# A change to a kernel

A Trainium2 kernel in raw Bass. Each change is traced through the code before it is run; then its result is given, and at the end why.

## The inputs

From the reference program:

~~~python
kernel_name = 'mk_gnn_resnorm_d1_gnn_r8_304728'
_drawn_inputs = setup_inputs
def setup_inputs(seed: int=0):
    np.random.seed(seed)
    _w = jnp.asarray
    def _rec_inputs():
        import jax
        import jax.numpy as jnp
        _gk = jax.random.key(seed)
        x = -0.000202 + 1 * jax.random.normal(jax.random.fold_in(_gk, 1), (12500, 64), jnp.float32)
        src = jax.random.randint(jax.random.fold_in(_gk, 2), (400000,), 0, 12500, jnp.int32)
        dst = jax.random.randint(jax.random.fold_in(_gk, 3), (400000,), 0, 12500, jnp.int32)
        _o = jnp.argsort(dst, stable=True)
        src = src[_o]
        dst = dst[_o]
        edge_attr_16 = 0.000196303 + 1.00016 * jax.random.normal(jax.random.fold_in(_gk, 11), (400000, 16), jnp.float32)
        return (x, src, dst, edge_attr_16)
    x, src, dst, edge_attr_16 = _rec_inputs()
    def _L0_gnn_setup():
        import jax, jax.numpy as jnp
        import numpy as np
        N_NODES = 12500
        N_EDGES = 200000
        HIDDEN = 64
        EDGE_DIM = 16
        key = jax.random.key(seed)
        ks = jax.random.split(key, 9)
        x = jax.random.normal(ks[0], (N_NODES, HIDDEN), dtype=jnp.float32)
        edge_index = jax.random.randint(ks[1], (2, N_EDGES), 0, N_NODES, dtype=jnp.int32)
        edge_attr = jax.random.normal(ks[2], (N_EDGES, EDGE_DIM), dtype=jnp.float32)
        s1 = 1.0 / np.sqrt(HIDDEN * 2 + EDGE_DIM)
        s2 = 1.0 / np.sqrt(HIDDEN)
        s3 = 1.0 / np.sqrt(HIDDEN * 2)
        W1 = jax.random.uniform(ks[3], (HIDDEN * 2 + EDGE_DIM, HIDDEN), jnp.float32, -s1, s1)
        b1 = jax.random.uniform(ks[4], (HIDDEN,), jnp.float32, -s1, s1)
        W2 = jax.random.uniform(ks[5], (HIDDEN, HIDDEN), jnp.float32, -s2, s2)
        b2 = jax.random.uniform(ks[6], (HIDDEN,), jnp.float32, -s2, s2)
        W3 = jax.random.uniform(ks[7], (HIDDEN * 2, HIDDEN), jnp.float32, -s3, s3)
        b3 = jax.random.uniform(ks[8], (HIDDEN,), jnp.float32, -s3, s3)
        return {'x': x, 'edge_index': edge_index, 'edge_attr': edge_attr, 'W1': W1, 'b1': b1, 'W2': W2, 'b2': b2, 'W3': W3, 'b3': b3}
    _L0_gnn_all = _L0_gnn_setup()
    _L0_gnn_in = {k: v for k, v in _L0_gnn_all.items() if k in ('W1', 'b1', 'W2', 'b2', 'W3', 'b3')}
    del _L0_gnn_all
    return {'x': x, 'src': src, 'dst': dst, 'edge_attr_16': edge_attr_16, 'L0_gnn_W1': _L0_gnn_in['W1'], 'L0_gnn_b1': _L0_gnn_in['b1'], 'L0_gnn_W2': _L0_gnn_in['W2'], 'L0_gnn_b2': _L0_gnn_in['b2'], 'L0_gnn_W3': _L0_gnn_in['W3'], 'L0_gnn_b3': _L0_gnn_in['b3']}
def setup_inputs(seed=0):
    import zlib
    import numpy as np
    out = dict(_drawn_inputs(seed))
    spreads = {}
    factors = {}
    for name, (base, spread) in spreads.items():
        noise = np.random.default_rng([zlib.crc32(name.encode()), seed]).standard_normal(out[name].shape)
        drawn = base * np.exp(spread * noise) if base else spread * noise
        out[name] = jnp.asarray(drawn.astype(out[name].dtype))
    for name, factor in factors.items():
        out[name] = (out[name] * factor).astype(out[name].dtype)
    return out
~~~

## The kernel

This version passes the check below. Parts that the changes do not touch are left out, as marked.

~~~python
import concourse.bass as bass
import concourse.mybir as mybir
from contextlib import ExitStack
def gnn_layer(nc, x, src, dst, edge_attr, W1, b1, W2, b2, W3, b3, out):
    F32, I32, F32R = mybir.dt.float32, mybir.dt.int32, mybir.dt.float32r
    ALU, ACT, AX = mybir.AluOpType, mybir.ActivationFunctionType, mybir.AxisListType
    P = 128
    N, H = x.shape
    E, D = edge_attr.shape
    T = 8
    HT = T // 2
    G = P * T
    FULL = E // G
    TT = (E - FULL * G) // P
    assert 0 < TT < T and E == FULL * G + TT * P and 2 * H == P and T * D == P
    NG = FULL + 1
# ... lines 17 to 22 stand in the diff
    N0 = (NT - 1) * P
    NREM = N - N0
    EPS = 1e-5
    C = HT * P
    B = 24
    BODIES = FULL // B
    S = 12
    CH = 8
    RING = 3
    NW = 6
    LEAD = 4
    CHUNKS = FULL // CH
    assert B % S == 0 and B == CH * RING and B % NW == 0 and FULL - CHUNKS * CH < CH - 1 and FULL > BODIES * B
    LT = B * G * N // (E * P)
    LN = LT * P
    PER_GROUP = LN // B
# ... lines 39 to 83 stand in the diff
            return ctx.enter_context(nc.sbuf_tensor(name, shape, dt))
        def pb(name, banks=()):
            return ctx.enter_context(nc.psum_tensor(name, [P, *banks, C], F32))
        def sem(name):
            return ctx.enter_context(nc.semaphore(name))
        node_d = nc.dram_tensor("node_terms", [NPAD, 2 * H], F32, kind="Internal").ap()
        sums = sb("sums", [P, NPAD])
        parts = sb("parts", [P, PARTS, NT, H], F32R)
        edge_in = sb("edge_in", [P, S, T, P])
        src_i = sb("src_i", [P, RING, CH, T], I32)
# ... lines 94 to 99 left out
        ident = sb("ident", [P, P])
        iota = sb("iota", [P, P])
        ones = sb("ones", [P, P])
# ... lines 103 to 108 left out
        w3a = sb("w3a", [P, H])
# ... lines 110 to 121 left out
        flags_i = sb("flags_i", [2, 1], I32)
        tail_dst = sb("tail_dst", [P, TT], I32)
        tail_ends = sb("tail_ends", [P, 2, TT])
        ends = sb("ends", [P, Q + 1])
# ... lines 126 to 137 stand in the diff
        msg = sb("msg", [P, HT, 2, H])
        beyond = sb("beyond", [P, 4, T])
        every = sb("every", [P, H])
        pair = sb("pair", [P, 2, 2, H])
        lot_T = sb("lot_T", [P, LN])
        y = sb("y", [P, T, H])
        term = sb("term", [P, T, H])
# ... lines 145 to 148 left out
        done_mark = sb("done_mark", [1, 1])
        in_ps = pb("in_ps", (2,))
# ... lines 151 to 160 stand in the diff
        s_w = sem("weights_loaded")
        s_chk = sem("check_step")
# ... lines 163 to 172 left out
        s_src = [sem(f"src_loaded{q}") for q in range(RING)]
        s_dst = [sem(f"dst_loaded{q}") for q in range(RING)]
        s_ea = [sem(f"ea_loaded{q}") for q in range(RING)]
# ... lines 176 to 179 left out
        s_xg = [sem(f"x_gathered{s}") for s in range(S)]
# ... lines 181 to 196 left out
        s_added = sem("window_added")
        s_find = sem("find_step")
        s_diag = sem("key_diag_made")
        s_keys = sem("keys_spread")
        s_rowsT = sem("rows_T_made")
        s_round = sem("round_done")
        s_picked = sem("rows_picked")
        s_row = sem("picked_tile_made")
# ... lines 205 to 227 left out
        lots, final = Lot("lot"), Lot("final")
        s_sums = sem("sums_complete")
        block = ctx.enter_context(nc.Block())
        ANY = 2
# ... lines 232 to 255 left out
        def done(k, v):
            return k * B + (v + 1)
        def ring(v):
            return v // CH % RING, v % CH
        def loaded(k, v):
            return k * 16 + 16 * (v // B + 1)
        @block.sync
        def _(sp):
# ... lines 264 to 302 left out
            def load_window(g, w):
                at = sp.value_load(base_i[0:1, bass.ds(g, 1)], min_val=0, max_val=LASTW)
# ... lines 305 to 347 left out
            with sp.Else():
                for q in range(RING):
                    sp.wait_ge(s_src[q], 16)
# ... lines 351 to 353 left out
                def load_any(g):
                    sp.dma_start(src_i[:, 0, 0, :], src_v[g]).then_inc(a_load, 16)
# ... lines 356 to 363 left out
                sp.dma_start(src_i[:, 0, 0, 0:TT], src_t).then_inc(a_load, 16)
# ... lines 365 to 368 left out
            first = LOTS * LT
            sp.dma_start(y[:, 0:LAST_T - 1, :], x[first * P:N0, :].rearrange("(k p) f -> p k f", p=P)).then_inc(final.x, 16)
            sp.dma_start(y[0:NREM, LAST_T - 1, :], x[N0:N, :]).then_inc(final.x, 16)
            sp.dma_start(term[:, :, :], node_v[:, first:NT, H:2 * H]).then_inc(final.term, 16)
            sp.wait_ge(final.norm, 1)
            sp.dma_start(out[first * P:N0, :].rearrange("(k p) f -> p k f", p=P), y[:, 0:LAST_T - 1, :]).then_inc(final.out, 16)
            sp.dma_start(out[N0:N, :], y[0:NREM, LAST_T - 1, :]).then_inc(final.out, 16)
            sp.wait_ge(final.out, 32)
        @block.gpsimd
        def _(pool):
            nc.gpsimd.memset(ident[:], 0.0).then_inc(s_ident, 1)
            pool.wait_ge(s_ident, 1)
            nc.gpsimd.affine_select(out=ident[:], in_=ident[:], compare_op=ALU.not_equal, fill=1.0, base=0,
                                    pattern=[[-1, P]], channel_multiplier=1).then_inc(s_ident, 1)
            nc.gpsimd.iota(iota[:], pattern=[[1, P]], base=0, channel_multiplier=0,
# ... lines 384 to 390 stand in the diff
            def gather(indices, to_slot, tiles, arrived):
                for t in range(tiles):
                    pool.indirect_dma_start(
                        out=edge_in[:, to_slot, t, XS], out_offset=None, in_=x[:, :],
                        in_offset=bass.IndirectOffsetOnAxis(ap=indices[:, t:t + 1], axis=0),
                    ).then_inc(arrived, 16)
            def fill(k, v, tiles):
                q, column_of = ring(v)
                if column_of == 0:
                    pool.wait_ge(s_src[q], loaded(k, v))
                    pool.nop(nofuse=True)
                gather(src_i[:, q, column_of, :], v % S, tiles, s_xg[v % S])
            for g in range(S):
# ... lines 404 to 406 left out
            with pool.If(general == 0):
                def refill(k, v, tiles):
# ... lines 409 to 419 stand in the diff
                gather(src_i[:, ring(FULL)[0], FULL % CH, :], FULL % S, TT, s_xg[FULL % S])
            with pool.Else():
                def gather_both(tiles):
                    gather(src_i[:, 0, 0, :], SRC, tiles, a_gath[SRC])
# ... lines 424 to 431 left out
        def _(act):
# ... lines 433 to 436 left out
            for a in range(2):
                half = slice(a * H, a * H + H)
# ... lines 439 to 451 left out
            nc.scalar.copy(sums[:, NPAD // 2:NPAD], zero_col[:, :].to_broadcast([P, NPAD - NPAD // 2])).then_inc(s_clear, 1)
            def place_ea(k, v, tail=False):
                q, column_of = ring(v)
                act.wait_ge(s_ea[q], loaded(k, v))
                if tail:
                    act.wait_ge(s_tail_ea, 16)
                nc.scalar.copy(edge_in[:, v % S, :, EA],
                               ea[:, q, column_of, :].rearrange("p (t d) -> p t d", d=D)).then_inc(s_eac, 1)
            def copy_inputs(k, v):
                act.wait_ge(s_in_T, done(k, v))
                nc.scalar.copy(in_T[:, :, :], in_ps[:, :, :]).then_inc(s_in_c, 1)
            def first_silu(k, v):
                act.wait_ge(s_z1, done(k, v))
                nc.scalar.activation(h_T[:, :], z1_ps[:, :], ACT.Silu, bias=b1_col[:, :]).then_inc(s_h, 1)
            def second_silu(k, v):
                act.wait_ge(s_biased, done(k, v))
                nc.scalar.activation(z2_ps[:, :], z2_ps[:, :], ACT.Silu, bias=zero_col[:, :]).then_inc(s_msg, 1)
            act.wait_ge(s_flag, 1)
            general = act.value_load(flags_i[0:1, 0:1], min_val=0, max_val=1)
            late = act.value_load(flags_i[1:2, 0:1], min_val=0, max_val=1)
# ... lines 472 to 492 stand in the diff
                if with_lot and u == LOT_STD:
                    deviation(lots, k - 1, LT)
            def redo(first):
                with act.Fori(0, LOTS) as b:
                    act.wait_ge(s_sums, 1)
                    read_lot(b + first, b)
                    update(lots, b + first, LT)
                    deviation(lots, b + first, LT)
            with act.If(general == 0):
                for g in range(LEAD):
                    place_ea(0, g)
                copy_inputs(0, 0)
# ... lines 505 to 517 stand in the diff
                def any_group(g, loaded_to, tiles):
                    act.wait_ge(a_load, loaded_to)
                    nc.scalar.copy(edge_in[:, SRC, 0:tiles, EA],
# ... lines 521 to 533 left out
        def _(dve):
# ... lines 535 to 543 left out
            nc.vector.memset(w_node[:, :, :, :], 0.0)
            nc.vector.memset(b_node[:, :, :], 0.0)
# ... lines 546 to 552 stand in the diff
            nc.vector.tensor_reduce(lo[:, :], dst_g[:, :, :], AX.X, ALU.min)
            step_of(nc.vector.tensor_scalar(base_g[:, :], dst_g[:, :, 0], float(LASTW), None, ALU.min))
            dve.wait_ge(s_ident, 2)
            for q in range(Q):
                last = nc.vector.tensor_scalar(base_diag[:, q, :], ident[:, :], base_g[:, q:q + 1], None, ALU.mult)
            step_of(last)
            dve.wait_ge(s_const, 4)
            nc.vector.tensor_copy(agg_ps[:, IOTA], iota[:, OH])
# ... lines 561 to 590 left out
            for n, (a, b) in enumerate(BANKS):
                first, second = (parts[:, i, a:b, :] for i in range(PARTS))
# ... lines 593 to 606 left out
            def prepare(k, v, tail=False):
                q, column_of = ring(v)
                dve.wait_ge(s_dst[q], loaded(k, v))
                if tail:
                    dve.wait_ge(s_tail_dst, 16 * 2)
                nc.vector.tensor_scalar(dst_rel[:, v % 2, :], dst_i[:, q, column_of, :], base_bc[:, bass.ds(k * B + v, 1)], None,
                                        ALU.subtract).then_inc(s_rel, 1)
                dve.wait_ge(s_rel, done(k, v))
                nc.vector.tensor_scalar(beyond[:, v % 4, :], dst_rel[:, v % 2, :], dst_rel[:, v % 2, 0:1], None, ALU.is_gt)
                nc.vector.tensor_tensor(
                    edge_in[:, v % S, :, OH], agg_ps[:, IOTA].unsqueeze(1).to_broadcast([P, T, WIN]),
                    dst_rel[:, v % 2, :].unsqueeze(2).to_broadcast([P, T, WIN]), ALU.is_equal).then_inc(s_oh, 1)
# ... lines 619 to 622 left out
            def add_bias(k, v):
                dve.wait_ge(s_z2, done(k, v))
                z2 = z2_ps[:, :].rearrange("p (k f) -> p k f", f=H)
                nc.vector.tensor_add(z2, z2, b2_rep[:, :].unsqueeze(1).to_broadcast([P, T, H])).then_inc(s_biased, 1)
            def pair_messages(k, v, tail=False):
                dve.wait_ge(s_msg, done(k, v))
                if tail:
                    for tile in range(TT, T):
                        at = tile % HT * P + tile // HT * H
                        ins = nc.vector.memset(z2_ps[:, at:at + H], 0.0)
                    ins.then_inc(s_cut, 1)
                    dve.wait_ge(s_cut, 1)
                nc.vector.tensor_reduce(every[:, :], z2_ps[:, :].rearrange("p (k f) -> p f k", f=H),
                                        AX.X, ALU.add).then_inc(s_every, 1)
                dve.wait_ge(s_every, done(k, v))
                messages = z2_ps[:, :].rearrange("p (c a f) -> p c a f", a=2, f=H)
                nc.vector.tensor_mul(messages, messages,
                                     beyond[:, v % 4, :].rearrange("p (a c) -> p c a", a=2).unsqueeze(3).to_broadcast([P, HT, 2, H])
                                     ).then_inc(s_masked, 1)
                dve.wait_ge(s_masked, done(k, v))
                nc.vector.tensor_reduce(pair[:, v % 2, 1, :], z2_ps[:, :].rearrange("p (k f) -> p f k", f=H),
                                        AX.X, ALU.add).then_inc(s_other, 1)
                dve.wait_ge(s_other, done(k, v))
                nc.vector.tensor_sub(pair[:, v % 2, 0, :], every[:, :], pair[:, v % 2, 1, :]).then_inc(s_pair, 1)
            def add_messages(k, v):
                at = window_start(k * B + v)
# ... lines 649 to 708 stand in the diff
                nc.vector.tensor_add(y[:, 0:m, :], y[:, 0:m, :], term[:, 0:m, :]).then_inc(of.res, 1)
                dve.wait_ge(of.res, n + 1)
                nc.vector.tensor_reduce(total[:, 0:m], y[:, 0:m, :], AX.X, ALU.add).then_inc(of.tot, 1)
            def squares(of, n, m):
                dve.wait_ge(of.tot, n + 1)
                nc.vector.scalar_tensor_tensor(out=y[:, 0:m, :], in0=total[:, 0:m].unsqueeze(2).to_broadcast([P, m, H]),
                                               scalar=-1.0 / H, in1=y[:, 0:m, :], op0=ALU.mult, op1=ALU.add).then_inc(of.cen, 1)
                dve.wait_ge(of.cen, n + 1)
                nc.vector.tensor_mul(term[:, 0:m, :], y[:, 0:m, :], y[:, 0:m, :]).then_inc(of.sq, 1)
            def variance(of, n, m):
                dve.wait_ge(of.sq, n + 1)
                nc.vector.tensor_reduce(var[:, 0:m], term[:, 0:m, :], AX.X, ALU.add).then_inc(of.sqr, 1)
                dve.wait_ge(of.sqr, n + 1)
                nc.vector.tensor_scalar(var[:, 0:m], var[:, 0:m], 1.0 / H, EPS, ALU.mult, ALU.add).then_inc(of.var, 1)
            def normalise(of, n, m):
                dve.wait_ge(of.std, n + 1)
                nc.vector.reciprocal(rstd[:, 0:m], rstd[:, 0:m]).then_inc(of.rstd, 1)
# ... lines 726 to 739 stand in the diff
                    squares(lots, k - 1, LT)
                if with_lot and u == LOT_SQ + 1:
# ... lines 742 to 759 stand in the diff
                    normalise(lots, b + first, LT)
            with dve.If(general == 0):
                for g in range(LEAD):
# ... lines 763 to 779 stand in the diff
                with dve.If(late == 1):
                    redo(LOTS)
            with dve.Else():
                any_tiles = edge_in[:, ANY, :, :]
                def any_group(g, loaded_to, tiles):
# ... lines 785 to 795 left out
                    with dve.Fori(0, NT) as k:
                        dve.wait_ge(a_rel, g * (NT + 1) + k + 1)
                        nc.vector.tensor_tensor(
                            any_tiles, iota[:, :].unsqueeze(1).to_broadcast([P, T, P]),
                            dst_rel[:, 0, :].unsqueeze(2).to_broadcast([P, T, P]), ALU.is_equal).then_inc(a_oh, 1)
                        dve.wait_ge(a_oh, g * NT + k + 1)
                        nc.vector.tensor_scalar(dst_rel[:, 0, :], dst_rel[:, 0, :], float(-P), None,
                                                ALU.add).then_inc(a_rel, 1)
                        dve.wait_ge(a_agg, g * NT + k + 1)
                        window = sums[H:P, bass.ds(k * P, P)]
                        nc.vector.tensor_add(window, window, agg_ps[H:P, 0:P]).then_inc(a_added, 1)
                for s in range(S):
                    dve.wait_ge(s_xg[s], 16 * tiles_of(s))
                nc.vector.memset(edge_in[:, SRC:DST + 1, :, :], 0.0).then_inc(a_clear, 1)
                with dve.Fori(0, FULL) as g:
                    any_group(g, g * 48 + 48, T)
                any_group(FULL, FULL * 48 + 48, TT)
# ... lines 813 to 819 stand in the diff
            normalise(final, 0, LAST_T)
        @block.tensor
        def _(pe):
            pe.wait_ge(s_ident, 2)
            pe.wait_ge(s_chk, 2)
            nc.tensor.matmul(z1_ps[:, 0:Q * P], ones[:, :], base_diag[:, :, :].rearrange("p q c -> p (q c)"),
                             start=True, stop=True).then_inc(s_base, 1)
            pe.wait_ge(s_chk, 9 + 3 * (Q + 1))
            nc.tensor.transpose(z2_ps[0:2, 0:P], outside[:, :], ident[:, :]).then_inc(s_out_T, 1)
            pe.wait_ge(s_x, 16 * 2)
            pe.wait_ge(s_w, 16 * n_weights)
            for n in range(len(BANKS) + 1):
                if n < len(BANKS):
# ... lines 833 to 835 left out
                    for j in range((b - a) // 2):
                        last = nc.tensor.transpose(in_ps[:, n % 2, j * P:(j + 1) * P],
                                                   xs[:, a + 2 * j:a + 2 * j + 2, :].rearrange("p k f -> p (k f)"), ident[:, :])
                    last.then_inc(s_xT, 1)
                if n:
# ... lines 841 to 844 left out
                    for j in range((b - a) // 2):
                        last = nc.tensor.matmul(pick_ps[(n - 1) % 2][:, j * 2 * P:(j + 1) * 2 * P],
                                                in_T[:, (n - 1) % 2, j * P:(j + 1) * P],
                                                w_node[:, :, :, :].rearrange("p a b f -> p (a b f)"), start=True, stop=True)
                    last.then_inc(s_node, 1)
            pe.wait_ge(s_nodec, len(BANKS))
            pe.wait_ge(s_flag, 1)
            def transpose_tiles(s):
                for t in range(T):
                    last = nc.tensor.transpose(in_ps[:, t // HT, t % HT * P:(t % HT + 1) * P],
                                               edge_in[:, s, t, :], ident[:, :])
                return last
            def transpose_inputs(k, v):
# ... lines 858 to 866 stand in the diff
                pe.wait_ge(s_in_c, done(k, v))
                nc.tensor.matmul(z1_ps[0:H, :], w_in[:, v % NW, :], in_T[:, 0, :], start=True, stop=True)
                nc.tensor.matmul(z1_ps[H:P, :], w_in[:, v % NW, :], in_T[:, 1, :], start=True, stop=True).then_inc(s_z1, 1)
            def by_edges():
                for c in range(HT):
                    last = nc.tensor.matmul(z2_ps[:, c * P:(c + 1) * P], h_T[:, c * P:(c + 1) * P], w2_bd[:, :],
                                            start=True, stop=True)
                return last
# ... lines 875 to 884 stand in the diff
                for i, tile in ((0, 0), (1, TT - 1 if tail else T - 1)):
# ... lines 886 to 953 stand in the diff
                def any_group(g, gathered):
                    pe.wait_ge(a_eac, g + 1)
                    for ends, w in ((SRC, w_in[:, 0, :]), (DST, w_dst[:, :])):
# ... lines 957 to 959 left out
                        for half in range(2):
                            last = nc.tensor.matmul(z1_ps[half * H:(half + 1) * H, :], w, in_T[:, half, :],
                                                    start=(ends == SRC), stop=(ends == DST))
                    last.then_inc(a_z1, 1)
# ... lines 964 to 967 left out
                    with pe.Fori(0, NT) as k:
                        pe.wait_ge(a_oh, g * NT + k + 1)
                        for t in range(T):
                            last = nc.tensor.matmul(agg_ps[H:P, 0:P], msg[:, t % HT, t // HT, :], edge_in[:, ANY, t, :],
                                                    start=(t == 0), stop=(t == T - 1))
                        last.then_inc(a_agg, 1)
                with pe.Fori(0, FULL) as g:
                    any_group(g, g * (16 * T) + 16 * T)
# ... lines 976 to 982 stand in the diff
    import concourse.bacc as _bacc
    from concourse import mybir as _mybir
# ... lines 985 to 987 left out
    for name in _INS:
        a = _np.ascontiguousarray(inputs[name])
        arrays[f"in_{name}_dram"] = a
        args.append(nc.dram_tensor(f"in_{name}_dram", a.shape, _mybir.dt.from_np(a.dtype), kind="ExternalInput").ap())
# ... lines 992 to 995 left out
~~~

## The check

Each version is built for the chip and then run in the instruction-level simulator with its race detector on. The run must end, and the outputs must be finite and agree with the reference within bounds. A version can fail by a data race, a semaphore race, a deadlock, NaN or inf, wrong values, a read of memory that it has not written, or a refusal by the build. The simulator fills memory that was never written with NaN and refuses most reads of bytes that still belong to an earlier tile.

## Change 1, to the kernel above

~~~diff
--- before.py
+++ after.py
@@ -17,6 +17,7 @@
     WIN = P - H - D
     LASTW = N - WIN
     IOTA, KEYS = slice(WIN, 2 * WIN), slice(2 * WIN, 2 * WIN + P)
+    UPD = slice(KEYS.stop, HT * P)
     OH, XS, EA = slice(0, WIN), slice(WIN, WIN + H), slice(WIN + H, P)
     NT = -(-N // P)
     NPAD = NT * P
@@ -39,45 +40,57 @@
     LOTS = BODIES - 1
     LAST_T = NT - LOTS * LT
     SETTLED = 4
-    LOT_READ, LOT_SUM, LOT_ZC, LOT_SILU, LOT_MEAN, LOT_SQ, LOT_STD, LOT_NORM, LOT_STORE = 8, 9, 10, 11, 12, 13, 14, 15, 17
-    assert LN % B == 0 and LAST_T == T and LT < T and SETTLED <= LOT_READ
+    LOT_READ, LOT_SUM, LOT_SILU, LOT_MEAN, LOT_SQ, LOT_STD, LOT_NORM, LOT_STORE = 8, (9, 10), 11, 12, 13, 14, 15, 17
+    LH = LT // 2
+    assert LN % B == 0 and LT % 2 == 0 and LAST_T == T and LT < T and SETTLED <= LOT_READ
     QF = FULL // P
     QR = FULL - QF * P
     Q = QF + 1
     PER_BODY = 21
     PICKED = T - 1
     PARTS = 2
-    HOTS = 3
+    ROW_SETS, HOTS = 3, 4
     HB = C // H
     ROUNDS = 2
+    PICK_BANKS = 3
     PLACES = ROUNDS * HB
     SETS = -(-NT // PLACES)
-    PLACE_MASK = P * (PLACES - 1)
     PIECES = [(r, c) for r in range(ROUNDS) for c in range(SETS) if c * PLACES + r * HB < NT]
     NP = len(PIECES)
-    assert P * PLACES * (1 << (SETS - 1).bit_length()) > NPAD and PER_BODY % HOTS == 0
+    FIRST = 3
+    ROW_MASK, PLACE_SHIFT = P - 1, (PLACES - 1).bit_length()
+    PLACE_MASK = P * (PLACES - 1)
+    SET_MASK = P * ((1 << (SETS - 1).bit_length()) - 1)
+    assert 1 << PLACE_SHIFT == PLACES and (SET_MASK + P) * PLACES > NPAD and SETS * P <= 1024
     def spot(piece):
-        return piece * B // (PER_BODY * NP)
-    KEY_MASK = sum(P * PLACES << i for i in range((SETS - 1).bit_length())) + P - 1
-    BEGUN = [spot(i * NP) for i in range(PER_BODY)]
-    HALF = [spot(i * NP + sum(r == 0 for r, _ in PIECES) - 1) for i in range(PER_BODY)]
-    ENDED = [spot(i * NP + NP - 1) for i in range(PER_BODY)]
-    TARGET = [e + 4 for e in ENDED]
-    assert len(set(BEGUN)) == len(set(t % B for t in TARGET)) == PER_BODY and max(TARGET) < B + S
-    FIRST_PICK, BODY_OF = min(TARGET), {t % B: i for i, t in enumerate(TARGET)}
+        return FIRST + piece * B // (PER_BODY * NP)
+    def ended(n, r):
+        return n * NP + max(j for j, (of, _) in enumerate(PIECES) if of == r)
+    PICKS = 0
+    while spot(ended(PICKS, ROUNDS - 1)) + LEAD + 1 < FULL:
+        PICKS += 1
+    BEGUN = [spot(n * NP) for n in range(PICKS)]
+    TARGET = [spot(ended(n, ROUNDS - 1)) + LEAD + 1 for n in range(PICKS)]
+    PICK_OF = {g: n for n, g in enumerate(TARGET)}
+    assert len(set(BEGUN)) == len(PICK_OF) == PICKS and all(e - NP * (ROW_SETS - 1) < n * NP for n in range(PICKS)
+                                                            for e in [ended(n, ROUNDS - 1)])
+    KEYS_IN, ROWS_IN, DIAG_IN = ({b - back: n for n, b in enumerate(BEGUN)} for back in (2, 2, 3))
+    HALF_STEP = PER_BODY * NP // (2 * B)
+    def read_in(n, r):
+        e = ended(n, r)
+        return spot(e) - (e < HALF_STEP or spot(e - HALF_STEP) < spot(e))
+    READ_IN = {}
+    for n in range(PICKS):
+        for r in range(ROUNDS):
+            READ_IN.setdefault(read_in(n, r), []).append((n, r))
     def picked(g):
-        i = BODY_OF.get(g % B)
-        return i is not None and 0 <= (g - TARGET[i]) // B < BODIES
+        return g in PICK_OF
     def tiles_of(g):
         return TT if g == FULL else T - picked(g)
     def rows_landed(k, v):
         def upto(g):
             return sum(tiles_of(h) for h in range(g % S, g + 1, S))
-        if isinstance(k, int):
-            return 16 * upto(k * B + v)
-        each = upto(2 * B + v) - upto(B + v)
-        assert all(upto(q * B + v) == upto(B + v) + (q - 1) * each for q in range(1, BODIES) if q * B + v < FULL)
-        return k * (16 * each) + 16 * (upto(B + v) - each)
+        return 16 * upto(k * B + v)
     ctx = ExitStack()
     with ctx:
         def sb(name, shape, dt=F32):
@@ -126,12 +139,13 @@
         ends_all = sb("ends_all", [P, 1])
         key_of = sb("key_of", [P, SETS])
         place_of = sb("place_of", [P, PLACES])
-        find_i = sb("find_i", [P, 2], I32)
-        find = sb("find", [P, 2])
-        key_diag = sb("key_diag", [P, P])
+        find_i = sb("find_i", [P, 3, CH], I32)
+        find = sb("find", [P, 2, CH])
+        ones_r = sb("ones_r", [P, P], F32R)
+        key_diag = sb("key_diag", [P, P], F32R)
         hot_place = [sb("hot_place0", [P, HOTS, HB]), sb("hot_place1", [P, HOTS, HB], I32)]
         kept = sb("kept", [P, HB, H])
-        rows_T = sb("rows_T", [P, HOTS, SETS, P], F32R)
+        rows_T = sb("rows_T", [P, ROW_SETS, SETS, P], F32R)
         dst_rel = sb("dst_rel", [P, 2, T])
         in_T = sb("in_T", [P, 2, C])
         h_T = sb("h_T", [P, C])
@@ -151,10 +165,10 @@
         z1_ps = pb("z1_ps")
         z2_ps = pb("z2_ps")
         agg_ps = pb("agg_ps")
-        pick_ps = [pb("pick_ps0"), pb("pick_ps1")]
-        upd_ps = pb("upd_ps")
+        pick_ps = [pb(f"pick_ps{i}") for i in range(PICK_BANKS)]
         s_zeroed = sem("zeroed")
         s_ident = sem("ident_made")
+        s_ones = sem("ones_made")
         s_const = sem("iotas_made")
         s_dst_g = sem("dst_g_loaded")
         s_x = sem("x_loaded")
@@ -384,7 +398,7 @@
                            allow_small_or_imprecise_dtypes=True).then_inc(s_const, 1)
             nc.gpsimd.iota(early[:], pattern=[[P * PER_GROUP, Q]], base=-PER_GROUP * SETTLED, channel_multiplier=PER_GROUP,
                            allow_small_or_imprecise_dtypes=True).then_inc(s_const, 1)
-            nc.gpsimd.iota(key_of[:], pattern=[[P * PLACES, SETS]], base=0, channel_multiplier=1,
+            nc.gpsimd.iota(key_of[:], pattern=[[P, SETS]], base=0, channel_multiplier=1,
                            allow_small_or_imprecise_dtypes=True).then_inc(s_const, 1)
             nc.gpsimd.iota(place_of[:], pattern=[[P, PLACES]], base=0, channel_multiplier=0,
                            allow_small_or_imprecise_dtypes=True).then_inc(s_const, 1)
@@ -409,11 +423,7 @@
                     pool.wait_ge(s_in_T, done(k, v - S))
                     pool.nop(nofuse=True)
                     fill(k, v, tiles)
-                turns = (FULL - S) // B
-                for k in range(turns):
-                    for v in range(S, S + B):
-                        refill(k, v, T - ((v % B) in BODY_OF))
-                for g in range(S + turns * B, FULL):
+                for g in range(S, FULL):
                     refill(0, g, tiles_of(g))
                 pool.wait_ge(s_in_T, FULL - S + 1)
                 pool.wait_ge(s_tail, 16)
@@ -472,21 +482,23 @@
             def read_lot(n, b):
                 nc.scalar.copy(lot_T[:, :], sums[:, bass.ds(b * LN, LN)]).then_inc(lots.read, 1)
             def update(of, n, m):
-                act.wait_ge(of.summed, n + 1)
+                act.wait_ge(of.summed, n * 2 + 2)
                 nc.scalar.activation(term[:, 0:m, :], term[:, 0:m, :], ACT.Silu, bias=zero_col[:, :]).then_inc(of.upd, 1)
             def deviation(of, n, m):
                 act.wait_ge(of.var, n + 1)
                 nc.scalar.activation(rstd[:, 0:m], var[:, 0:m], ACT.Sqrt).then_inc(of.std, 1)
                 nc.scalar.activation(tables[:, :], zero_col[:, :], ACT.Silu, bias=zero_col[:, :])
-            def step(k, u, with_lot=False):
-                first_silu(k, u + 1)
-                if not (isinstance(k, int) and k * B + u + 2 > FULL):
-                    copy_inputs(k, u + 2)
-                if not (isinstance(k, int) and k * B + u + LEAD > FULL):
-                    place_ea(k, u + LEAD, tail=isinstance(k, int) and k * B + u + LEAD == FULL)
-                second_silu(k, u + 1)
+            def step(g):
+                k, u = g // B, g % B
+                with_lot = 0 < k < BODIES
+                first_silu(0, g + 1)
+                if g + 2 <= FULL:
+                    copy_inputs(0, g + 2)
+                if g + LEAD <= FULL:
+                    place_ea(0, g + LEAD, tail=g + LEAD == FULL)
+                second_silu(0, g + 1)
                 if with_lot and u == LOT_READ:
-                    act.wait_ge(s_added, done(k, LOT_READ))
+                    act.wait_ge(s_added, done(0, g))
                     read_lot(k - 1, k - 1)
                 if with_lot and u == LOT_SILU:
                     update(lots, k - 1, LT)
@@ -505,13 +517,8 @@
                 first_silu(0, 0)
                 copy_inputs(0, 1)
                 second_silu(0, 0)
-                for u in range(B):
-                    step(0, u)
-                for k in range(1, BODIES):
-                    for u in range(B):
-                        step(k, u, with_lot=True)
-                for u in range(FULL - BODIES * B):
-                    step(BODIES, u)
+                for g in range(FULL):
+                    step(g)
                 with act.If(late == 1):
                     redo(LOTS)
             with act.Else():
@@ -546,7 +553,9 @@
             nc.vector.memset(w2_bd[:, :], 0.0)
             nc.vector.memset(zero_col[:, :], 0.0).then_inc(s_zeroed, 1)
             nc.vector.memset(no_node[:, :], -1)
-            nc.vector.memset(ones[:, :], 1.0)
+            nc.vector.memset(ones[:, :], 1.0).then_inc(s_ones, 1)
+            dve.wait_ge(s_ones, 1)
+            nc.vector.tensor_copy(ones_r[:, :], ones[:, :])
             nc.vector.memset(y[:, :, :], 0.0).then_inc(lots.out, 16)
             dve.wait_ge(s_dst_g, 5 * 16)
             nc.vector.tensor_reduce(hi[:, :], dst_g[:, :, :], AX.X, ALU.max)
@@ -649,60 +658,56 @@
                 dve.wait_ge(s_agg, done(k, v))
                 window = sums[:, bass.ds(at, WIN)]
                 nc.vector.tensor_add(window, window, agg_ps[:, OH]).then_inc(s_added, 1)
-            def find_rows(k, i):
-                v = TARGET[i % PER_BODY] + i // PER_BODY * B
-                n = k * PER_BODY + i
-                q, column_of = ring(v)
-                dve.wait_ge(s_src[q], loaded(k, v))
-                of = src_i[:, q, column_of, PICKED:PICKED + 1]
-                nc.vector.tensor_scalar(find_i[:, 0:1], of, KEY_MASK, None, ALU.bitwise_and).then_inc(s_find, 1)
-                nc.vector.tensor_scalar(find_i[:, 1:2], of, PLACE_MASK, None, ALU.bitwise_and).then_inc(s_find, 1)
-                dve.wait_ge(s_find, n * 3 + 2)
-                nc.vector.tensor_copy(find[:, :], find_i[:, :]).then_inc(s_find, 1)
-                dve.wait_ge(s_find, n * 3 + 3)
-                nc.vector.tensor_scalar(key_diag[:, :], ident[:, :], find[:, 0:1], None, ALU.mult).then_inc(s_diag, 1)
+            def find_rows(c):
+                q = c % RING
+                dve.wait_ge(s_src[q], 16 * (c // RING + 1))
+                of = src_i[:, q, :, PICKED]
+                nc.vector.tensor_scalar(find_i[:, 0, :], of, ROW_MASK, None, ALU.bitwise_and).then_inc(s_find, 1)
+                nc.vector.tensor_scalar(find_i[:, 1, :], of, PLACE_SHIFT, SET_MASK, ALU.logical_shift_right,
+                                        ALU.bitwise_and).then_inc(s_find, 1)
+                nc.vector.tensor_scalar(find_i[:, 2, :], of, PLACE_MASK, None, ALU.bitwise_and).then_inc(s_find, 1)
+                dve.wait_ge(s_find, (c - TARGET[0] // CH) * 5 + 3)
+                nc.vector.tensor_tensor(find[:, 0, :], find_i[:, 0, :], find_i[:, 1, :], ALU.add).then_inc(s_find, 1)
+                nc.vector.tensor_copy(find[:, 1, :], find_i[:, 2, :]).then_inc(s_find, 1)
+            def make_diag(n):
+                c, column_of = TARGET[n] // CH, TARGET[n] % CH
+                if n == 0 or TARGET[n - 1] // CH < c:
+                    find_rows(c)
+                dve.wait_ge(s_find, (c - TARGET[0] // CH) * 5 + 5)
+                nc.vector.tensor_scalar(key_diag[:, :], ident[:, :], find[:, 0, column_of:column_of + 1], None,
+                                        ALU.mult).then_inc(s_diag, 1)
+            def make_rows(n):
+                column_of = TARGET[n] % CH
                 for r in range(ROUNDS):
-                    nc.vector.tensor_tensor(hot_place[r][:, i % HOTS, :], place_of[:, r * HB:r * HB + HB],
-                                            find[:, 1:2].to_broadcast([P, HB]), ALU.is_equal)
-            def make_rows(k, i):
-                n = k * PER_BODY + i
+                    nc.vector.tensor_tensor(hot_place[r][:, n % HOTS, :], place_of[:, r * HB:r * HB + HB],
+                                            find[:, 1, column_of:column_of + 1].to_broadcast([P, HB]), ALU.is_equal)
                 dve.wait_ge(s_keys, n + 1)
-                nc.vector.tensor_tensor(rows_T[:, i % HOTS, :, :], agg_ps[:, KEYS].unsqueeze(1).to_broadcast([P, SETS, P]),
+                nc.vector.tensor_tensor(rows_T[:, n % ROW_SETS, :, :], agg_ps[:, KEYS].unsqueeze(1).to_broadcast([P, SETS, P]),
                                         key_of[:, :].unsqueeze(2).to_broadcast([P, SETS, P]), ALU.is_equal).then_inc(s_rowsT, 1)
-            def pick(k, i, r):
-                n = k * PER_BODY + i
-                dve.wait_ge(s_round, n * ROUNDS + (r + 1))
-                rows = pick_ps[r][:, :].rearrange("p (k f) -> p k f", f=H)
-                hot = hot_place[r][:, i % HOTS, :].unsqueeze(2).to_broadcast([P, HB, H])
+            def pick(n, r):
+                at = n * ROUNDS + r
+                dve.wait_ge(s_round, at + 1)
+                rows = pick_ps[at % PICK_BANKS][:, :].rearrange("p (k f) -> p k f", f=H)
+                hot = hot_place[r][:, n % HOTS, :].unsqueeze(2).to_broadcast([P, HB, H])
                 if r == 0:
-                    if not (isinstance(k, int) and n == 0):
+                    if n:
                         dve.wait_ge(s_row, n)
                     nc.vector.tensor_mul(kept[:, :, :], rows, hot).then_inc(s_picked, 1)
                 else:
-                    dve.wait_ge(s_picked, n * ROUNDS + 1)
+                    dve.wait_ge(s_picked, at)
                     dve.nop(nofuse=True)
                     nc.vector.copy_predicated(kept[:, :, :], hot, rows).then_inc(s_picked, 1)
-            def place_rows(k, i):
-                n = k * PER_BODY + i
-                dve.wait_ge(s_picked, n * ROUNDS + ROUNDS)
-                nc.vector.tensor_reduce(edge_in[:, TARGET[i] % S, PICKED, XS], kept[:, :, :].rearrange("p k f -> p f k"),
-                                        AX.X, ALU.add).then_inc(s_row, 1)
-            def beside(k, u):
-                for i in range(PER_BODY):
-                    if HALF[i] == u:
-                        pick(k, i, 0)
-                    if ENDED[i] == u:
-                        pick(k, i, 1)
-                        place_rows(k, i)
+                    dve.wait_ge(s_picked, at + 1)
+                    nc.vector.tensor_reduce(edge_in[:, TARGET[n] % S, PICKED, XS], kept[:, :, :].rearrange("p k f -> p f k"),
+                                            AX.X, ALU.add).then_inc(s_row, 1)
             dve.wait_ge(s_clear, 2)
             dve.wait_ge(s_flag, 1)
             general = dve.value_load(flags_i[0:1, 0:1], min_val=0, max_val=1)
             late = dve.value_load(flags_i[1:2, 0:1], min_val=0, max_val=1)
-            def add_term(of, n, m):
-                dve.wait_ge(of.z3, n + 1)
+            def add_term(of, n, a, b, ps, z3, by):
+                dve.wait_ge(of.z3, z3)
                 dve.wait_ge(of.term, n * 16 + 16)
-                nc.vector.tensor_add(term[:, 0:m, :], term[:, 0:m, :],
-                                     upd_ps[:, 0:m * H].rearrange("p (k f) -> p k f", f=H)).then_inc(of.summed, 1)
+                nc.vector.tensor_add(term[:, a:b, :], term[:, a:b, :], ps.rearrange("p (k f) -> p k f", f=H)).then_inc(of.summed, by)
             def mean(of, n, m, x_loaded):
                 dve.wait_ge(of.upd, n + 1)
                 dve.wait_ge(of.x, x_loaded)
@@ -726,14 +731,26 @@
                 dve.wait_ge(of.rstd, n + 1)
                 nc.vector.tensor_mul(y[:, 0:m, :], y[:, 0:m, :],
                                      rstd[:, 0:m].unsqueeze(2).to_broadcast([P, m, H])).then_inc(of.norm, 1)
-            def step(k, u, with_picks=True, with_lot=False):
-                if with_picks and u in BEGUN:
-                    find_rows(k, BEGUN.index(u) + 1)
-                pair_messages(k, u)
-                if with_picks:
-                    beside(k, u)
-                if with_lot and u == LOT_ZC:
-                    add_term(lots, k - 1, LT)
+            def step(g):
+                k, u = g // B, g % B
+                with_lot = 0 < k < BODIES
+                add_bias(0, g + 1)
+                if with_lot and u == LOT_READ + 1:
+                    dve.wait_ge(lots.read, k)
+                add_messages(0, g)
+                if with_lot and u in LOT_SUM:
+                    half = LOT_SUM.index(u)
+                    add_term(lots, k - 1, half * LH, half * LH + LH, agg_ps[:, UPD.start:UPD.start + LH * H],
+                             k * 2 - 1 + half, 1)
+                if g + LEAD <= FULL:
+                    prepare(0, g + LEAD, tail=g + LEAD == FULL)
+                pair_messages(0, g + 1, tail=g + 1 == FULL)
+                if g in ROWS_IN:
+                    make_rows(ROWS_IN[g])
+                if g in DIAG_IN:
+                    make_diag(DIAG_IN[g])
+                for n, r in READ_IN.get(g, ()):
+                    pick(n, r)
                 if with_lot and u == LOT_MEAN:
                     mean(lots, k - 1, LT, k * 16)
                 if with_lot and u == LOT_SQ:
@@ -742,18 +759,9 @@
                     variance(lots, k - 1, LT)
                 if with_lot and u == LOT_NORM:
                     normalise(lots, k - 1, LT)
-                if with_lot and u == LOT_READ + 1:
-                    dve.wait_ge(lots.read, k)
-                add_bias(k, u + 1)
-                add_messages(k, u)
-                if with_picks and u in BEGUN:
-                    make_rows(k, BEGUN.index(u) + 1)
-                at = u + LEAD
-                if not (isinstance(k, int) and k * B + at > FULL):
-                    prepare(k, at, tail=isinstance(k, int) and k * B + at == FULL)
             def redo(first):
                 with dve.Fori(0, LOTS) as b:
-                    add_term(lots, b + first, LT)
+                    add_term(lots, b + first, 0, LT, pick_ps[0][:, 0:LT * H], b * 2 + (first * 2 + 2), 2)
                     mean(lots, b + first, LT, (b + first) * 16 + 16)
                     squares(lots, b + first, LT)
                     variance(lots, b + first, LT)
@@ -763,17 +771,10 @@
                     if g >= 2:
                         dve.wait_ge(s_oh, g - 1)
                     prepare(0, g)
-                find_rows(0, 0)
-                make_rows(0, 0)
                 add_bias(0, 0)
-                for u in range(B):
-                    step(0, u)
-                for k in range(1, BODIES):
-                    for u in range(B):
-                        step(k, u, with_lot=True)
-                for u in range(FULL - BODIES * B):
-                    step(BODIES, u, with_picks=False)
-                pair_messages(0, FULL, tail=True)
+                pair_messages(0, 0)
+                for g in range(FULL):
+                    step(g)
                 add_messages(0, FULL)
                 dve.wait_ge(s_added, NG)
                 nc.vector.memset(done_mark[:, :], 0.0).then_inc(s_sums, 1)
@@ -813,7 +814,7 @@
                 dve.wait_ge(a_added, NG * NT)
                 nc.vector.memset(done_mark[:, :], 0.0).then_inc(s_sums, 1)
                 redo(0)
-            add_term(final, 0, LAST_T)
+            add_term(final, 0, 0, LAST_T, pick_ps[0][:, 0:LAST_T * H], 2, 2)
             mean(final, 0, LAST_T, 32)
             squares(final, 0, LAST_T)
             variance(final, 0, LAST_T)
@@ -858,9 +859,8 @@
                 pe.wait_ge(s_oh, done(k, v))
                 pe.wait_ge(s_eac, done(k, v))
                 pe.wait_ge(s_xg[v % S], rows_landed(k, v))
-                i = BODY_OF.get(v % B)
-                if i is not None and (not isinstance(k, int) or picked(k * B + v)):
-                    pe.wait_ge(s_row, (k + (v - TARGET[i]) // B) * PER_BODY + (i + 1))
+                if picked(k * B + v):
+                    pe.wait_ge(s_row, PICK_OF[k * B + v] + 1)
                 transpose_tiles(v % S).then_inc(s_in_T, 1)
             def first_layer(k, v):
                 pe.wait_ge(s_win[v % NW], k * (16 * (B // NW)) + 16 * (v // NW + 1))
@@ -875,10 +875,9 @@
             def second_layer(k, v):
                 pe.wait_ge(s_h, done(k, v))
                 by_edges().then_inc(s_z2, 1)
-            def spread_keys(k, i):
-                n = k * PER_BODY + i
+            def spread_keys(n):
                 pe.wait_ge(s_diag, n + 1)
-                nc.tensor.matmul(agg_ps[:, KEYS], ones[:, :], key_diag[:, :], start=True, stop=True).then_inc(s_keys, 1)
+                nc.tensor.matmul(agg_ps[:, KEYS], ones_r[:, :], key_diag[:, :], start=True, stop=True).then_inc(s_keys, 1)
             def wait_for_pair(k, v):
                 pe.wait_ge(s_pair, done(k, v))
             def sum_messages(k, v, tail=False):
@@ -886,68 +885,65 @@
                     last = nc.tensor.matmul(agg_ps[i * H:(i + 1) * H, OH], pair[:, v % 2, i, :], edge_in[:, v % S, tile, OH],
                                             start=True, stop=True)
                 last.then_inc(s_agg, 1)
-            def pick_piece(k, i, piece):
-                n = k * PER_BODY + i
+            def pick_piece(n, piece):
                 r, c = PIECES[piece]
+                at = n * ROUNDS + r
                 a = c * PLACES + r * HB
                 b = min(NT, a + HB)
                 if piece == 0:
                     pe.wait_ge(s_rowsT, n + 1)
-                if c == 0 and not (isinstance(k, int) and n == 0):
-                    pe.wait_ge(s_picked, (n - 1) * ROUNDS + (r + 1))
+                if c == 0 and at >= PICK_BANKS:
+                    pe.wait_ge(s_picked, at - PICK_BANKS + 1)
                 done_with = (r, c + 1) not in PIECES
                 for j in range(PARTS):
-                    last = nc.tensor.matmul(pick_ps[r][:, 0:(b - a) * H], rows_T[:, i % HOTS, c, :],
+                    last = nc.tensor.matmul(pick_ps[at % PICK_BANKS][:, 0:(b - a) * H], rows_T[:, n % ROW_SETS, c, :],
                                             parts[:, j, a:b, :].rearrange("p k f -> p (k f)"),
                                             start=(c == 0 and j == 0), stop=(done_with and j == PARTS - 1))
                 if done_with:
                     last.then_inc(s_round, 1)
-            def pieces(k, u):
-                for piece in range(PER_BODY * NP):
-                    if spot(piece) == u:
-                        pick_piece(k, piece // NP, piece % NP)
+            def pieces(g):
+                for piece in range(PICKS * NP):
+                    if spot(piece) == g:
+                        pick_piece(piece // NP, piece % NP)
             general = pe.value_load(flags_i[0:1, 0:1], min_val=0, max_val=1)
             late = pe.value_load(flags_i[1:2, 0:1], min_val=0, max_val=1)
-            def update(of, n, m, lot):
+            def update(of, ps, lot, m, by):
                 for t in range(m):
-                    last = nc.tensor.matmul(upd_ps[:, t * H:(t + 1) * H], lot[:, t * P:(t + 1) * P], w3a[:, :],
+                    last = nc.tensor.matmul(ps[:, t * H:(t + 1) * H], lot[:, t * P:(t + 1) * P], w3a[:, :],
                                             start=True, stop=True)
-                last.then_inc(of.z3, 1)
-            def step(k, u, with_picks=True, with_lot=False):
-                first_layer(k, u + 1)
-                if not (isinstance(k, int) and k * B + u + 2 > FULL):
-                    transpose_inputs(k, u + 2)
-                if with_lot and u == LOT_SUM:
+                last.then_inc(of.z3, by)
+            def step(g):
+                k, u = g // B, g % B
+                first_layer(0, g + 1)
+                if g + 2 <= FULL:
+                    transpose_inputs(0, g + 2)
+                pieces(g)
+                wait_for_pair(0, g)
+                second_layer(0, g + 1)
+                if g - 1 in ROWS_IN:
+                    pe.wait_ge(s_rowsT, ROWS_IN[g - 1] + 1)
+                if g in KEYS_IN:
+                    spread_keys(KEYS_IN[g])
+                if 0 < k < BODIES and u in LOT_SUM:
+                    half = LOT_SUM.index(u)
                     pe.wait_ge(lots.read, k)
-                    update(lots, k - 1, LT, lot_T)
-                if with_picks:
-                    pieces(k, u)
-                wait_for_pair(k, u)
-                if with_picks and u in BEGUN:
-                    spread_keys(k, BEGUN.index(u) + 1)
-                second_layer(k, u + 1)
-                sum_messages(k, u)
+                    update(lots, agg_ps[:, UPD], lot_T[:, half * LH * P:(half + 1) * LH * P], LH, 1)
+                sum_messages(0, g)
             def redo(first):
                 with pe.Fori(0, LOTS) as b:
                     pe.wait_ge(lots.read, b + (first + 1))
-                    update(lots, b + first, LT, lot_T)
-                pe.wait_ge(lots.summed, first + LOTS)
+                    update(lots, pick_ps[0], lot_T, LT, 2)
+                pe.wait_ge(lots.summed, (first + LOTS) * 2)
             with pe.If(general == 0):
                 transpose_inputs(0, 0)
                 first_layer(0, 0)
                 transpose_inputs(0, 1)
-                spread_keys(0, 0)
                 second_layer(0, 0)
-                for u in range(B):
-                    step(0, u)
-                for k in range(1, BODIES):
-                    for u in range(B):
-                        step(k, u, with_lot=True)
-                for u in range(FULL - BODIES * B):
-                    step(BODIES, u, with_picks=False)
+                for g in range(FULL):
+                    step(g)
                 wait_for_pair(0, FULL)
                 sum_messages(0, FULL, tail=True)
-                pe.wait_ge(lots.summed, LOTS)
+                pe.wait_ge(lots.summed, LOTS * 2)
                 with pe.If(late == 1):
                     redo(LOTS)
             with pe.Else():
@@ -976,7 +972,7 @@
                 any_group(FULL, 16 * (T * FULL + TT))
                 redo(0)
             pe.wait_ge(s_sums, 1)
-            update(final, 0, LAST_T, sums[:, LOTS * LN:NPAD])
+            update(final, pick_ps[0], sums[:, LOTS * LN:NPAD], LAST_T, 2)
 _INS = ["x", "src", "dst", "edge_attr_16", "L0_gnn_W1", "L0_gnn_b1", "L0_gnn_W2", "L0_gnn_b2", "L0_gnn_W3", "L0_gnn_b3"]
 def kernel(**inputs):
     import numpy as _np
~~~

### Trace

1. Hunks in order.
- `UPD`: new column slice of `agg_ps`.
- Constants: `LOT_SUM`=(9,10), `LH`, `ROW_SETS`=3, `HOTS`=4, `PICK_BANKS`=3, global pick schedule (`spot`, `TARGET`, `KEYS_IN`, `ROWS_IN`, `DIAG_IN`, `READ_IN`), static `rows_landed`.
- SBUF: `find_i` [P,3,8], `find` [P,2,8], new `ones_r`, `key_diag` F32R.
- PSUM: third `pick_ps`, `upd_ps` removed; `s_ones`.
- Pool: `key_of` step P; `refill` over global g.
- ACT: `summed` counted by two; `step(g)`.
- DVE: `ones_r` copy; chunked `find_rows`, `make_diag`, `make_rows`, `pick`; `add_term` arguments; reordered `step`; `redo` and final use `pick_ps[0]`.
- PE: `s_row` wait, `spread_keys`, `pick_piece` on rotating banks, `update`, `step`.

2. Numbers. FULL=390, TT=5, NT=98, WIN=48, IOTA 48:96, KEYS 96:224, UPD 224:512, BODIES=16, LT=6, LH=3, LOTS=15, HB=8, PLACES=16, SETS=7. PIECES: r=0 c=0..6, r=1 c=0..5, NP=13. spot(p)=3+24p//273=3+8p//91, HALF_STEP=5. BEGUN = 3,4,5,6,7,8,9,11,...; TARGET[n]=spot(13n+12)+5 = 9,10,11,12,13,14,15,17,...
Asserts: SET_MASK=896, 1024·16>12544, 896≤1024; 13n+12−26<13n; BEGUN and TARGET advance 8/7 per pick, so distinct. All hold.

3. Space and bounds. PSUM: `in_ps` 2 + `z1_ps`, `z2_ps`, `agg_ps` + 3 = 8 banks. `rows_T` stays three deep; `ones_r` adds 512 bytes. `update` writes UPD columns 0:192 of 288; `redo` 384 and final 512 columns fit one bank.

4. Key arithmetic. Node = c·2048 + place·128 + p. `src & 127`=p; `(src>>4) & 896`=c·128; the sum equals `key_of[p,c]`=c·128+p. Keys are at most 895. The add takes int32 inputs, exact in fp32. Both ops of the shift instruction are bitwise. `key_diag` and `ones_r` are F32R written by VectorE, both matmul operands F32R; how many bits float32r keeps the Trainium skill does not say; keys need ten.

5. Deadlock? DVE step g: `add_bias(g+1)` needs PE `second_layer(g+1)`, after `wait_for_pair(g)`, met by DVE step g−1. `add_messages(g)` needs `sum_messages(g)`. `make_diag(n)` sits in step BEGUN−3, `spread_keys(n)` in PE step BEGUN−2, `make_rows(n)` in DVE step BEGUN−2, `pick_piece` in PE step BEGUN: forward order. `pick(n,r)` in DVE step s reads a round ending in PE step s or s+1; PE step s+1 pieces need `pair(s)` (earlier), `s_row` for g=s+3 (read by TARGET−5), `s_rowsT` from step ≤ s−1, and `s_picked` of round at−3 or earlier. Example: at=0 ends p=6, spot 3, spot(1)=3, read step 3; at=1 ends p=12, spot 4, spot(7)=3, read step 3; round 3 starts p=20, spot 4, needs pick 0, made first in step 3. A round spans 6–7 pieces of 11.4 per step, so waits refer to lower `at`, and picks run in `at` order. No cycle.

6. `agg_ps` bank: do PE writes meet DVE reads? PE step g writes KEYS, UPD, OH after `wait_for_pair(g)`, which is `pair_messages(g)` in DVE step g−1. That step's `add_messages`, `add_term` and `prepare` precede it; the pair chain waits on its own later DVE instructions. `make_rows` follows it, and is covered by `if g - 1 in ROWS_IN: pe.wait_ge(s_rowsT, ROWS_IN[g - 1] + 1)`. DVE step g reads the bank only after `s_agg` ≥ g+1, raised by the last of PE's writes; the Trainium skill, TensorE: Matmul & The Clock Gate, states matmuls end in program order. Every write has start=True; its bit clearing leaves IOTA data intact. Prologue `prepare(0..3)` precedes `pair_messages(0,0)`. Separation holds.

7. `key_diag` rewrite. `make_diag(n+1)` in step BEGUN[n]−2 or later follows `make_rows(n)`, which waited `s_keys` ≥ n+1. In a gap step (DIAG step 8, n=7) `make_rows(6)` ran in step 7. Ordered.

8. `rows_T` slot n%3. `make_rows(3)` in DVE step 4 overwrites slot 0; pick 0 pieces end in PE step 4, before `second_layer(5)`, waited by `add_bias(5)` in DVE step 4. In general BEGUN[n]−2 ≥ spot(13n−27): the gap is 27 pieces = 2.37 steps, at least 2. Closed by the `s_z2` wait.

9. `hot_place` slot n%4 and `find`. `make_rows(n)` runs in step BEGUN[n]−2 and reads `find[:, 1, TARGET[n] % CH]`. In a non-gap step `make_diag(n+1)` follows in the same step, rows before diag, with no chunk change; `find_rows` overwrites `find` only in a gap step, so `make_rows(n)` reads the old chunk. In a gap, `make_rows(n)` ran a step earlier. Example: TARGET[6]=15, TARGET[7]=17; rows(6) step 7, diag(7) step 8. The overwrite `tensor_copy(find[:, 1, :], ...)` follows waits on `s_find`, raised by DVE instructions issued after the read on the FIFO queue. The read-after-write is closed by the `s_find` wait of 5 per chunk in `make_diag`. Counts: three increments, wait 3, two more, wait 5; every chunk from `TARGET[0] // CH` on holds a target. Slot overwrite: rows(4) in step 5, pick 0 read in step 3; generally pick n−4 is read by spot(13n−40), and 40 pieces is 3.5 steps. Values survive. `pick` reads `hot` after `rows_T` completion was seen by PE, returned through `s_round`.

10. `src_i` read by DVE. `find_rows(1)` in step 0 waits `s_src[1]` ≥16. Later chunks are read about 8 steps before the chunk begins, while Pool already needs the chunk 12 groups ahead. The loader's waits for ring reuse are left out. Reuse three chunks later comes long after the read. The wait value 16·(c//3+1) matches `loaded(0,v)`. PICKS stops at TARGET<390, chunk 48 at most, columns ≤5.

11. `edge_in` picked tile. Written at step ≥ TARGET−6; the slot's previous group TARGET−12 was transposed in PE step TARGET−14. Pool gathers T−1 tiles for picked groups through `tiles_of`; group 9, 10, 11 are picked, and the prologue fill at lines 404–406 is left out. The passing TARGET[0] was 5, also below S, and the printed `dve.wait_ge(s_xg[s], 16 * tiles_of(s))` agrees with a `tiles_of` fill.

12. `z2_ps` and `pair`. `pair_messages(g+1)` follows `second_silu(g+1)`; PE overwrites `z2_ps` only after `wait_for_pair(g+1)`. `pair[(g+1)%2]` was last read by `sum_messages(g−1)`, waited in step g−1. `beyond[(g+4)%4]` is rewritten after `pair(g)`. `edge_in` OH slot g+4 is free. Tail: step 389 makes `pair_messages(390, tail)`; s_pair totals 391.

13. Lots. PE u=9,10 raise z3 to 2k−1, 2k; `add_term` waits `k*2-1+half`; ACT waits 2(k−1)+2=2k. Second half overwrites UPD in PE step u=10 after `pair(g)`, which follows the first `add_term`. `read_lot` waits `s_added` ≥ g+1 at u=8; DVE u=9 waits `lots.read` before `add_messages`. ACT `update` at u=11 ends that step; `mean` at DVE u=12 has it. `lot_T` is rewritten a body later. Redo: z3 = 2(first+b)+2, summed likewise; with first=0 both start at 0. Final: z3 2, summed 2, ACT n=0 wants 2. `pick_ps[0]` is written in redo and final after `s_sums`, raised after all picks; redo trip b+1 overwriting it is reached through ACT `deviation`, after `add_term`.

14. Forecast. No certain fault appears on the printed lines. The riskiest new access is the PE write into `agg_ps` beside `make_rows`, closed by `pe.wait_ge(s_rowsT, ROWS_IN[g - 1] + 1)`; next is the `src_i` ring reuse under left-out waits. A pass is expected.

Verdict before the run: it passes the check (chance of passing: 66 in 100).

### Result

The version passed the check. It also gave the right result on a Trainium2 chip.

## Why change 1 passed

A near version failed with a data race:

~~~text
PsumBankConflict: PSUM bank conflict (core 0): DVE READ(agg_ps) and the earlier PE WRITE(agg_ps) both use PSUM bank 4, partitions 0-31, and nothing orders them: the earlier instruction is PE instruction #1404 and engine DVE is only synchronized with PE instructions through #1401.
Prior Instruction I-38968 :  PE Matmult out=[dt.float32@agg_ps_set+352:[[512, 128], [1, 64]]] in=[dt.float32@w3a_set:[[64, 128], [1, 64]], dt.float32@lot_T_set+256:[[768, 128], [1, 128]]] start_tensor_calc=True stop_tensor_calc=True tile_size=(128, 128) tile_position=(0, 0)  update:S[lot_z3_done]++1
[cut]
~~~

From that version to this one:

~~~diff
--- before.py
+++ after.py
@@ -925,9 +925,9 @@
                 if g in KEYS_IN:
                     spread_keys(KEYS_IN[g])
-                sum_messages(0, g)
                 if 0 < k < BODIES and u in LOT_SUM:
                     half = LOT_SUM.index(u)
                     pe.wait_ge(lots.read, k)
                     update(lots, agg_ps[:, UPD], lot_T[:, half * LH * P:(half + 1) * LH * P], LH, 1)
+                sum_messages(0, g)
             def redo(first):
                 with pe.Fori(0, LOTS) as b:
~~~

`agg_ps` is one PSUM bank. It already held `OH`, `IOTA` and `KEYS`, and the change adds `UPD` to it. The Trainium skill, PSUM — Partial Sum Buffer, states the rule: two engines on one bank × quadrant collide even on disjoint columns, so the guard goes by bank.

In PE's `step`, `sum_messages(0, g)` is the last write to the bank, after `spread_keys` and `update`, and its last matmul raises `s_agg`. Matmuls complete in program order, by the Trainium skill, TensorE: Matmul & The Clock Gate. DVE's first read of the bank in its step, `add_messages`, follows `dve.wait_ge(s_agg, done(k, v))`, so that wait covers all three writers. In the other direction, PE writes follow `wait_for_pair(0, g)` and the `s_rowsT` wait for `make_rows`.

The near version issued `sum_messages` before `update`, so `s_agg` rose ahead of the LH = 3 update matmuls. The message fits: DVE is synchronized through #1401 and the write is #1404, three later. I-38968 writes at +352 = 224 + 2·64, reads `lot_T_set+256` = 2·128 and raises `lot_z3_done`: the third matmul of the first half. The reader is not named. It is likely `add_messages` reading `agg_ps[:, OH]`, since `add_term` waits on `z3`. The near version on a chip: not run. Before the change, `update` wrote its own bank, `upd_ps`.

The trace in hindsight. Step 6 decided it: DVE reads the bank only after `s_agg`, "raised by the last of PE's writes". Step 14 ranked the write beside `make_rows` riskiest, while the near version broke at `update` against the `s_agg` wait. Steps 10 and 11 rested on left-out lines: the loader's ring waits and the prologue fill. Step 10 bounded the target columns but did not note that `src_i[:, q, :, PICKED]` reads all eight columns of chunk 48. The pass settles these for the simulator. The right result on the chip settles step 4's float32r doubt for these inputs.

To carry over. When a matmul output moves into a PSUM bank × quadrant that another engine already reads, check that by its first read in the step the reading engine has passed a wait that covers every PE write there which does not itself wait for the reader, whatever the columns. Check also that the next PE write waits for every reader.
